# A change to a kernel

A Trainium2 kernel in Tile for eight cores. Each change is traced through the code before it is run; then its result is given, and at the end why.

## The inputs

From the reference program:

~~~python
kernel_name = 'mk_prb_d1_jaxref_r8_6e9a6e'
~~~

The reference program's inputs, by name, type and shape, before any split over the cores:

~~~text
L0_attn_x: bfloat16 [16, 256, 256]
L0_attn_wq: bfloat16 [256, 256]
L0_attn_wk: bfloat16 [256, 256]
L0_attn_wv: bfloat16 [256, 256]
L0_attn_wo: bfloat16 [256, 256]
L0_attn_fq1_w: bfloat16 [16, 16]
L0_attn_fq1_b: bfloat16 [16]
L0_attn_fq2_w: bfloat16 [16, 16]
L0_attn_fq2_b: bfloat16 [16]
L0_attn_fk1_w: bfloat16 [16, 16]
L0_attn_fk1_b: bfloat16 [16]
L0_attn_fk2_w: bfloat16 [16, 16]
L0_attn_fk2_b: bfloat16 [16]
L0_attn_norm_w: bfloat16 [16]
L0_ffn_router_w: bfloat16 [8, 256]
L0_ffn_gate_w: bfloat16 [8, 512, 256]
L0_ffn_up_w: bfloat16 [8, 512, 256]
L0_ffn_down_w: bfloat16 [8, 256, 512]
~~~

## The kernel

This version passes the check below.

~~~python
from contextlib import ExitStack
from concourse import mybir
from concourse.kernels.custom_comms.operand import get_peer_info
from concourse.libnrt import PhysicalAddress
from concourse.replica_groups import logical_to_physical_core_id
BF = mybir.dt.bfloat16
F32 = mybir.dt.float32
ALU = mybir.AluOpType
ACTF = mybir.ActivationFunctionType
AX = mybir.AxisListType
ENG = mybir.EngineType
ALL = ("core_a", "core_b", "hbm")
GROUPS = [list(range(8))]
CAP = 128
WIN = 76
def input_shard_spec():
    return {
        "L0_attn_x": (ALL, None, None),
        "L0_ffn_gate_w": (ALL, None, None),
        "L0_ffn_up_w": (ALL, None, None),
        "L0_ffn_down_w": (ALL, None, None),
    }
def kernel(tc, ins, outs):
    nc = tc.nc
    V, S, G, T = nc.vector, nc.scalar, nc.gpsimd, nc.tensor
    x, out = ins["L0_attn_x"], outs[0]
    with tc.sbuf_pool(name="cst", bufs=1) as cp, tc.sbuf_pool(name="rot", bufs=2) as rp, tc.psum_pool(
        name="ps", bufs=4
    ) as pp, ExitStack() as es:
        order = es.enter_context(ExitStack())
        order.enter_context(tc.manual_schedule(engines={ENG.PE, ENG.DVE, ENG.Activation, ENG.Pool, ENG.SP}))
        def mm(shape, dt=F32):
            return pp.tile(shape, dt, name="mm", tag="mm", bufs=7)
        def sb(name, shape, dt=BF):
            return cp.tile(shape, dt, name=name)
        gw = sb("gw", [128, 4, 256])
        uw = sb("uw", [128, 4, 256])
        dw = sb("dw", [128, 2, 512])
        xs = sb("xs", [128, 4, 256])
        wn = sb("wn", [128, 4, 2, 256])
        fw = sb("fw", [16, 4, 16])
        fb = sb("fb", [16, 5])
        rw = sb("rw", [8, 256])
        nc.sync.dma_start(
            out=xs[:].rearrange("p (b s) d -> p b s d", b=2), in_=x[:, :, :].rearrange("b (s p) d -> p b s d", p=128)
        )
        S.dma_start(out=uw[:], in_=ins["L0_ffn_up_w"][0].rearrange("(a p) h -> p a h", p=128))
        nc.sync.dma_start(out=gw[:], in_=ins["L0_ffn_gate_w"][0].rearrange("(a p) h -> p a h", p=128))
        nc.sync.dma_start(out=rw[:], in_=ins["L0_ffn_router_w"][:, :])
        for i, n in enumerate(["fq1", "fq2", "fk1", "fk2"]):
            nc.sync.dma_start(out=fw[:, i, :], in_=ins[f"L0_attn_{n}_w"][:, :])
        for i, n in ((2, "wv"), (1, "wk"), (0, "wq"), (3, "wo")):
            (nc.sync if i == 3 else S).dma_start(
                out=wn[:, i], in_=ins[f"L0_attn_{n}"][:, :].rearrange("(a p) d -> p a d", p=128)
            )
        oall = [sb(f"oall{i}", [128, 8, 256]) for i in range(8)]
        ones = sb("ones", [128, 128])
        ident = sb("ident", [128, 128])
        rep = sb("rep", [16, 128])
        bd = sb("bd", [128, 128])
        bdq = sb("bdq", [128, 128])
        cmask = sb("cmask", [128, 64])
        upper = sb("upper", [128, 128])
        em4 = sb("em4", [128, 4], F32)
        emask = sb("emask", [128, 2], F32)
        lmask = sb("lmask", [128, 8, 8])
        mhalf = sb("mhalf", [128, 32], F32)
        slot = sb("slot", [128, CAP, 8])
        pslot = sb("pslot", [CAP, 1], F32)
        nupper = sb("nupper", [128, 128])
        last = sb("last", [1, 8])
        hot = sb("hot", [128, 4, CAP, 8])
        V.memset(ones[:], 1.0)
        V.memset(mhalf[:], -0.5)
        V.memset(em4[:], 1.0)
        V.memset(last[:], CAP - 1.0)
        V.memset(lmask[:], 1.0)
        for t in (2, 3):
            V.memset(oall[t][:], 0.0)
        def asel(o, i, pat, op, base, cm):
            G.affine_select(out=o, in_=i, pattern=pat, compare_op=op, fill=0.0, base=base, channel_multiplier=cm)
        asel(ident[:], ones[:], [[1, 128]], ALU.is_equal, 0, -1)
        G.dma_start(out=dw[:], in_=ins["L0_ffn_down_w"][0].rearrange("(a p) h -> p a h", p=128))
        for i, n in enumerate(["fq1_b", "fq2_b", "fk1_b", "fk2_b", "norm_w"]):
            G.dma_start(out=fb[:, i : i + 1], in_=ins[f"L0_attn_{n}"][:].unsqueeze(1))
        asel(rep[:], ones[0:16, :], [[0, 8], [1, 16]], ALU.is_equal, 0, -1)
        asel(bd[:], ones[:], [[-16, 8], [0, 16]], ALU.is_ge, 0, 1)
        asel(bd[:], bd[:], [[16, 8], [0, 16]], ALU.is_ge, 15, -1)
        def late_constants():
            asel(lmask[:], lmask[:], [[1, 8], [-1, 8]], ALU.is_gt, 0, 0)
            G.iota(slot[:], pattern=[[1, CAP], [0, 8]], base=1, channel_multiplier=0, allow_small_or_imprecise_dtypes=True)
            asel(upper[:], ones[:], [[1, 128]], ALU.is_gt, 0, -1)
            G.tensor_scalar_mul(nupper[:], upper[:], -1.0)
            for a in range(2):
                G.memset(vb[a * 64 : a * 64 + 64, :, :, 1 - a, :], 0.0)
            for t in range(2):
                G.memset(hot[:, t:4:2, slice(0, CAP - WIN) if t else slice(WIN, CAP)], 0.0)
            asel(em4[:], em4[:], [[-32, 4]], ALU.is_ge, 0, 1)
            asel(em4[:], em4[:], [[32, 4]], ALU.is_ge, 15, -1)
            G.iota(pslot[:], pattern=[[0, 1]], base=1, channel_multiplier=1, allow_small_or_imprecise_dtypes=True)
            for a in range(2):
                asel(cmask[a * 64 : a * 64 + 64, :], ones[a * 64 : a * 64 + 64, 0:64], [[1, 64]], ALU.is_ge, 0, -1)
        gum = sb("gum", [128, 4, 512])
        dm = sb("dm", [128, 4, 256])
        gua = sb("gua", [128, 8, 4, 512])
        da = sb("da", [128, 8, 4, 256])
        osb = sb("osb", [128, 4, 256])
        most = sb("most", [16, 1], F32)
        mosts = sb("mosts", [16, 8, 1], F32)
        def busy(n):
            ps = mm([128, 128])
            for _ in range(n):
                T.matmul(ps[:], lhsT=ones[:], rhs=ones[:], start=True, stop=True)
        st = sb("st", [128, 4, 6], F32)
        mv = sb("mv", [128, 4, 2], F32)
        rs = sb("rs", [128, 4], F32)
        nm = sb("nm", [128, 4], F32)
        nr = sb("nr", [128, 4], F32)
        xn = sb("xn", [128, 4, 256])
        xT = sb("xT", [128, 2, 512])
        xnT = sb("xnT", [128, 2, 512])
        rwT = sb("rwT", [128, 2, 8])
        nmsw = sb("nmsw", [128, 4, 8], F32)
        lg = sb("lg", [128, 4, 8], F32)
        pr = sb("pr", [128, 4, 8], F32)
        wk = sb("wk", [128, 4, 8], F32)
        wkb = sb("wkb", [128, 4, 8])
        keep = sb("keep", [128, 4, 8])
        slots = sb("slots", [128, 4, 8])
        mx = sb("mx", [128, 4], F32)
        sm = sb("sm", [128, 4], F32)
        gt = sb("gt", [128, 4, 8, 8])
        eq = sb("eq", [128, 4, 8, 8])
        ahead = sb("ahead", [128, 4, 8, 8], F32)
        def transposed(dst, src, eng):
            for k in range(2):
                ps = mm([128, 512], BF)
                for t in range(4):
                    T.transpose(ps[:, t * 128 : t * 128 + 128], src[:, t, k * 128 : k * 128 + 128], ident[:])
                eng[k](dst[:, k, :], ps[:])
        busy(22)
        for t in range(4):
            V.bn_stats(st[:, t, :], xs[:, t, :])
        for t in range(4):
            V.bn_aggr(mv[:, t, :], st[:, t, :])
        V.tensor_scalar_add(rs[:], mv[:, :, 1], 1e-5)
        G.tensor_tensor(out=rs[:], in0=rs[:], in1=mhalf[:, 0:4], op=ALU.pow)
        V.tensor_scalar_mul(nm[:], mv[:, :, 0], -1.0)
        transposed(xT, xs, (S.copy, V.tensor_copy))
        for w, src in enumerate((gw, uw)):
            for k in range(2):
                ps = mm([128, 512], BF)
                for a in range(4):
                    T.transpose(ps[:, a * 128 : a * 128 + 128], src[:, a, k * 128 : k * 128 + 128], ident[:])
                (V.tensor_copy if k else S.copy)(gum[:, w * 2 + k, :], ps[:])
        for c in range(2):
            ps = mm([128, 2, 256], BF)
            for a in range(2):
                for k in range(2):
                    T.transpose(
                        ps[:, a, k * 128 : k * 128 + 128],
                        dw[:, k, (2 * c + a) * 128 : (2 * c + a) * 128 + 128],
                        ident[:],
                    )
            (V.tensor_copy if c else S.copy)(dm[:, 2 * c : 2 * c + 2, :], ps[:])
        cc = es.enter_context(
            tc.collective(
                replica_groups=GROUPS, shared_outs=[gua[:], da[:], mosts[:]] + [o[:] for o in oall], sems=11
            )
        )
        def gather(dst, src, sem):
            i = cc.remote_dma_broadcast_einops(dst, src, remote_sem=sem, repeat="R p f -> S p R f")
            cc.wait_inc(sem, i, acquire=[dst])
        gather(gua[:].rearrange("p r a f -> p r (a f)"), gum[:].rearrange("p a f -> p (a f)"), cc.sems[0])
        gather(da[:].rearrange("p r a f -> p r (a f)"), dm[:].rearrange("p a f -> p (a f)"), cc.sems[1])
        ps = mm([128, 2, 8], BF)
        for k in range(2):
            T.transpose(ps[:, k, :], rw[:, k * 128 : k * 128 + 128], ident[0:8, 0:8])
        V.tensor_copy(rwT[:], ps[:])
        busy(6)
        V.tensor_tensor(out=nr[:], in0=nm[:], in1=rs[:], op=ALU.mult)
        psw = mm([128, 8])
        for k in range(2):
            T.matmul(psw[:], lhsT=ones[:], rhs=rwT[:, k], start=k == 0, stop=k == 1)
        psl = mm([128, 4, 8])
        for t in range(4):
            for k in range(2):
                T.matmul(psl[:, t], lhsT=xT[:, k, t * 128 : t * 128 + 128], rhs=rwT[:, k], start=k == 0, stop=k == 1)
        def wide(a):
            return a.unsqueeze(2).broadcast_to([128, 4, 8])
        def center():
            V.tensor_tensor(
                out=nmsw[:], in0=wide(nm[:]), in1=psw[:].unsqueeze(1).broadcast_to([128, 4, 8]), op=ALU.mult
            )
            V.tensor_tensor(out=lg[:], in0=psl[:], in1=nmsw[:], op=ALU.add)
        def choose(b):
            ts = slice(2 * b, 2 * b + 2)
            p, g, q = pr[:, ts], gt[:, ts], eq[:, ts]
            pj = p.unsqueeze(2).broadcast_to([128, 2, 8, 8])
            pe = p.unsqueeze(3).broadcast_to([128, 2, 8, 8])
            lm = lmask[:].unsqueeze(1).broadcast_to([128, 2, 8, 8])
            return [
                lambda: V.tensor_tensor(out=q, in0=pj, in1=pe, op=ALU.is_equal),
                lambda: V.tensor_tensor(out=g, in0=pj, in1=pe, op=ALU.is_gt),
                lambda: V.tensor_tensor(out=q, in0=q, in1=lm, op=ALU.mult),
                lambda: V.tensor_tensor(out=g, in0=g, in1=q, op=ALU.add),
                lambda: V.tensor_tensor(out=ahead[:, ts], in0=g, in1=pj, op=ALU.mult),
                lambda: V.tensor_reduce(out=wk[:, ts], in_=ahead[:, ts], axis=AX.X, op=ALU.add),
                lambda: V.tensor_single_scalar(keep[:, ts], wk[:, ts], 0.9, op=ALU.is_le),
                lambda: enlist(b),
                lambda: V.tensor_tensor(out=wkb[:, ts], in0=keep[:, ts], in1=p, op=ALU.mult),
            ]
        def enlist(b):
            ps = mm([128, 2, 8])
            T.matmul(ps[:, 0], lhsT=upper[:], rhs=keep[:, 2 * b], start=True, stop=True)
            T.matmul(ps[:, 1], lhsT=nupper[:], rhs=keep[:, 2 * b + 1], start=True, stop=False)
            T.matmul(ps[:, 1], lhsT=ones[0:1, :], rhs=last[:], start=False, stop=True)
            ts = slice(2 * b, 2 * b + 2)
            V.scalar_tensor_tensor(slots[:, ts], ps[:], 1.0, keep[:, ts], op0=ALU.add, op1=ALU.mult)
        slotT = sb("slotT", [16, 2, 128])
        rows = [nc.dram_tensor(f"slot_rows{b}", [16, 128], BF) for b in range(2)]
        every = sb("every", [CAP, 2, 16, 128])
        def tell(b):
            ps = mm([16, 128], BF)
            T.transpose(ps[:], slots[:, 2 * b : 2 * b + 2].rearrange("p t e -> p (t e)"), ident[:])
            V.tensor_copy(slotT[:, b], ps[:])
            nc.sync.dma_start(out=rows[b][:, :], in_=slotT[:, b])
            nc.sync.dma_start(out=every[:, b], in_=rows[b][:, :].unsqueeze(0).broadcast_to([CAP, 16, 128]))
        chain = iter(
            [
                center,
                lambda: V.tensor_tensor(out=lg[:], in0=lg[:], in1=wide(rs[:]), op=ALU.mult),
                lambda: V.tensor_reduce(out=mx[:], in_=lg[:], axis=AX.X, op=ALU.max),
                lambda: V.tensor_tensor(out=lg[:], in0=lg[:], in1=wide(mx[:]), op=ALU.subtract),
                lambda: S.activation(pr[:], lg[:], ACTF.Exp),
                lambda: V.tensor_reduce(out=sm[:], in_=pr[:], axis=AX.X, op=ALU.add),
                lambda: V.reciprocal(sm[:], sm[:]),
                lambda: V.tensor_tensor(out=pr[:], in0=pr[:], in1=wide(sm[:]), op=ALU.mult),
                *choose(0),
                *choose(1),
            ]
        )
        def router(n):
            for _ in range(n):
                next(chain)()
        frep = sb("frep", [16, 4, 8, 16])
        fbd = sb("fbd", [128, 4, 128])
        bias = sb("bias", [128, 5], F32)
        wt = sb("wt", [128, 5, 2, 256])
        wot = sb("wot", [128, 2, 256])
        q = sb("q", [128, 2, 512])
        kk = sb("kk", [128, 2, 512])
        qeo = sb("qeo", [128, 2, 2, 512])
        kt = sb("kt", [128, 4, 256])
        def fold(i, copy=S.copy):
            wi, f = ((0, 0), (0, 1), (1, 2), (1, 3), (2, None))[i]
            ps = mm([128, 2, 256])
            for k in range(2):
                for g in range(2):
                    T.matmul(
                        ps[:, k, g * 128 : g * 128 + 128],
                        lhsT=wn[:, wi, g, k * 128 : k * 128 + 128],
                        rhs=ident[:] if f is None else fbd[:, f],
                        start=True,
                        stop=True,
                    )
            copy(wt[:, i], ps[:])
        def project(dst, b, g):
            pa, pb = mm([128, 512]), mm([128, 512])
            for pt, i in ((pa, b), (pb, b + 1)):
                for k in range(2):
                    T.matmul(
                        pt[:],
                        lhsT=wt[:, i, k, g * 128 : g * 128 + 128],
                        rhs=xnT[:, k, :],
                        start=k == 0,
                        stop=k == 1,
                    )
            t1 = rp.tile([128, 512], BF, name="t1")
            S.activation(t1[:], pa[:], ACTF.Identity, bias=bias[:, b : b + 1])
            V.scalar_tensor_tensor(dst[:, g], pb[:], bias[:, b + 1 : b + 2], t1[:], op0=ALU.add, op1=ALU.mult)
        def values(t):
            ps = mm([128, 16, 16])
            for k in range(2):
                T.matmul(ps[:], lhsT=xnT[:, k, t * 128 : t * 128 + 128], rhs=wt[:, 4, k], start=k == 0, stop=k == 1)
            S.copy(vb[0:64, t, :, 0, :], ps[0:64])
            S.copy(vb[64:128, t, :, 1, :], ps[64:128])
        over = sb("over", [1, 1], mybir.dt.int32)
        def longest():
            ps = mm([16, 4, 8])
            for t in range(4):
                T.matmul(ps[:, t], lhsT=ones[:, 0:16], rhs=keep[:, t], start=True, stop=True)
            cnt = sb("cnt", [16, 4, 8], F32)
            pair = sb("pair", [16, 2, 8], F32)
            one_, two_ = sb("one_", [16, 1], F32), sb("two_", [16, 1], F32)
            V.tensor_copy(cnt[:], ps[:])
            V.tensor_tensor(out=pair[:], in0=cnt[:, 0:4:2], in1=cnt[:, 1:4:2], op=ALU.add)
            V.tensor_reduce(out=one_[:], in_=cnt[:], axis=AX.XY, op=ALU.max)
            V.tensor_reduce(out=two_[:], in_=pair[:], axis=AX.XY, op=ALU.max)
            V.scalar_tensor_tensor(most[:], one_[:], float(CAP - WIN), two_[:], op0=ALU.add, op1=ALU.max)
            gather(mosts[:], most[:], cc.sems[10])
        def overflow():
            V.tensor_reduce(out=over[:], in_=mosts[0:1], axis=AX.XY, op=ALU.max)
        spread = sb("spread", [CAP, 4, 8, 128])
        xe = sb("xe", [128, 2, 8, 2, CAP])
        ws = sb("ws", [CAP, 2, 8], F32)
        def window(t):
            return slice(CAP - WIN, CAP) if t % 2 else slice(0, WIN)
        def mark(t):
            w = window(t)
            V.tensor_tensor(
                out=hot[:, t, w],
                in0=slot[:, w],
                in1=slots[:, t].unsqueeze(1).broadcast_to([128, WIN, 8]),
                op=ALU.is_equal,
            )
        def route_x(b, e0):
            ps = mm([128, 2, 2, CAP])
            for e in range(2):
                for k in range(2):
                    for t in range(2):
                        w = window(t)
                        T.matmul(
                            ps[:, e, k, w],
                            lhsT=xn[:, 2 * b + t, k * 128 : k * 128 + 128],
                            rhs=hot[:, 2 * b + t, w, e0 + e],
                            start=e == 0 and k == 0 and t == 0,
                            stop=t == 1,
                            skip_group_check=True,
                        )
            (V.tensor_copy if e0 % 4 else S.copy)(xe[:, b, e0 : e0 + 2], ps[:])
        def route_w(b):
            ps = mm([CAP, 8])
            for e in range(8):
                for t in range(2):
                    T.matmul(
                        ps[:, e : e + 1],
                        lhsT=hot[:, 2 * b + t, :, e],
                        rhs=wkb[:, 2 * b + t, e : e + 1],
                        start=t == 0,
                        stop=t == 1,
                    )
            V.tensor_copy(ws[:, b], ps[:])
        def route_y(b):
            V.tensor_scalar(
                spread[:, 2 * b : 2 * b + 2].rearrange("p t e c -> p (t e) c"),
                every[:, b],
                pslot[:],
                None,
                op0=ALU.is_equal,
            )
        oT = sb("oT", [128, 2, 512])
        kvs = sb("kvs", [128, 2, 2, 3, 128])
        sT = sb("sT", [128, 2, 4, 2, 2, 2, 64])
        def states(b):
            for g in range(2):
                ps = mm([128, 3, 8, 16])
                for j in range(3):
                    for i in range(j + 1):
                        t, a = 2 * b + i // 2, i % 2
                        T.matmul(
                            ps[:, j],
                            lhsT=kt[:, t, g * 128 : g * 128 + 128],
                            rhs=vb[:, t, g * 8 : g * 8 + 8, a, :],
                            start=i == 0,
                            stop=i == j,
                        )
                V.tensor_tensor(
                    out=kvs[:, b, g],
                    in0=ps[:].rearrange("p j h e -> p j (h e)"),
                    in1=bd[:].unsqueeze(1).broadcast_to([128, 3, 128]),
                    op=ALU.mult,
                )
        def scores(b, half):
            pss = {r: mm([128, 2, 2, 2, 64]) for r in (2 * half, 2 * half + 1)}
            for tt in range(2):
                for g in range(2):
                    for a in range(2):
                        c0 = (2 * b + tt) * 128 + a * 64
                        for r in pss:
                            T.matmul(
                                pss[r][a * 64 : a * 64 + 64, tt, g],
                                lhsT=kk[r * 32 : r * 32 + 32, g, c0 : c0 + 64],
                                rhs=qeo[r * 32 : r * 32 + 32, g, :, c0 : c0 + 64],
                                start=True,
                                stop=True,
                            )
            for r in pss:
                V.tensor_tensor(
                    out=sT[:, b, r].rearrange("p a b c f -> p (a b c) f"),
                    in0=pss[r][:].rearrange("p a b c f -> p (a b c) f"),
                    in1=cmask[:].unsqueeze(1).broadcast_to([128, 8, 64]),
                    op=ALU.mult,
                )
        def heads(b):
            po = mm([128, 2, 16, 16])
            for tt in range(2):
                rows = po[tt * 64 : tt * 64 + 64]
                t = 2 * b + tt
                first = True
                for a in range(2):
                    j = 2 * tt + a
                    if j == 0:
                        continue
                    for g in range(2):
                        c0 = t * 128 + a * 64
                        T.matmul(
                            rows[:, a, g * 8 : g * 8 + 8],
                            lhsT=q[:, g, c0 : c0 + 64],
                            rhs=kvs[:, b, g, j - 1],
                            start=first,
                            stop=False,
                            skip_group_check=True,
                        )
                        first = False
                for h in range(16):
                    p, par = h // 2, h % 2
                    T.matmul(
                        rows[:, :, h, :],
                        lhsT=sT[:, b, p % 4, tt, p // 4, par, :],
                        rhs=vb[:, t, h],
                        start=False,
                        stop=h == 15,
                        skip_group_check=True,
                    )
            sq = rp.tile([128, 32, 16], F32, name="sq")
            ob = rp.tile([128, 32, 16], F32, name="ob")
            ms = rp.tile([128, 32], F32, name="ms")
            on = rp.tile([128, 2, 256], BF, name="on")
            pv = po[:].rearrange("p a h e -> p (a h) e")
            S.activation(sq[:], pv, ACTF.Square, scale=0.25)
            S.copy(ob[:], pv)
            V.tensor_reduce(out=ms[:], in_=sq[:], axis=AX.X, op=ALU.add)
            V.tensor_scalar_add(ms[:], ms[:], 1e-5)
            G.tensor_tensor(out=ms[:], in0=ms[:], in1=mhalf[:], op=ALU.pow)
            G.tensor_tensor(
                out=on[:].rearrange("p a (h e) -> p (a h) e", e=16),
                in0=ob[:],
                in1=ms[:].unsqueeze(2).broadcast_to([128, 32, 16]),
                op=ALU.mult,
            )
            return on
        def turn(b, on):
            ps = mm([128, 2, 2, 128], BF)
            for k in range(2):
                for a in range(2):
                    T.transpose(ps[:, k, a], on[:, a, k * 128 : k * 128 + 128], ident[:])
            for k in range(2):
                dst = oT[:, k, b * 256 : b * 256 + 256].rearrange("p (t a c) -> p a t c", t=2, a=2)
                V.tensor_copy(dst, ps[:, k].rearrange("p a (t c) -> p a t c", t=2))
        def hidden(e, xin):
            pg, pu = mm([128, 4, CAP]), mm([128, 4, CAP])
            for pt, o in ((pg, 0), (pu, 2)):
                for i in range(4):
                    for k in range(2):
                        T.matmul(
                            pt[:, i],
                            lhsT=gua[:, e, o + k, i * 128 : i * 128 + 128],
                            rhs=xin[:, k],
                            start=k == 0,
                            stop=k == 1,
                        )
            sg = rp.tile([128, 4, CAP], BF, name="sg")
            h = rp.tile([128, 4, CAP], BF, name="h", bufs=5)
            S.activation(sg[:], pg[:], ACTF.Silu)
            V.tensor_tensor(out=h[:], in0=pu[:], in1=sg[:], op=ALU.mult)
            return h
        def down(b, e, h):
            py = mm([CAP, 256])
            for i in range(4):
                T.matmul(py[:], lhsT=h[:, i], rhs=da[:, e, i], start=i == 0, stop=i == 3)
            y = rp.tile([CAP, 256], BF, name="y", bufs=5)
            S.activation(y[:], py[:], ACTF.Copy, scale=ws[:, b, e : e + 1])
            return y
        def scatter(b, e, y, acc):
            for t in range(2):
                T.matmul(
                    acc[:, t],
                    lhsT=spread[:, 2 * b + t, e],
                    rhs=y[:],
                    start=e == 0 and t == 0,
                    stop=e == 7,
                    skip_group_check=True,
                )
        def experts(b, after=()):
            acc = pp.tile([128, 2, 256], F32, name="acc", tag="acc", bufs=1)
            hs, ys = {}, {}
            back, lag = (3, 5) if b == 0 else (1, 2)
            for i in range(8 + lag):
                if i < 8:
                    hs[i] = hidden(i, xe[:, b, i])
                if 0 <= i - back < 8:
                    ys[i - back] = down(b, i - back, hs[i - back])
                if 0 <= i - lag:
                    scatter(b, i - lag, ys[i - lag], acc)
                for at, fn in after:
                    if at == i:
                        fn(acc)
            return acc
        def silu_table():
            one = sb("one", [1, 1], F32)
            S.activation(one[:], ones[0:1, 0:1], ACTF.Silu)
        def center_x(t):
            if t in (1, 2):
                S.activation(xn[:, t], xs[:, t], ACTF.Identity, bias=nr[:, t : t + 1], scale=rs[:, t : t + 1])
            else:
                G.tensor_scalar(xn[:, t], xs[:, t], nm[:, t : t + 1], rs[:, t : t + 1], op0=ALU.add, op1=ALU.mult)
        def queries(g):
            project(q, 0, g)
        def split_queries(g):
            for par in range(2):
                G.tensor_scalar_mul(qeo[:, g, par], q[:, g], emask[:, par : par + 1])
        def keys(t, copy):
            ps = mm([128, 2, 256], BF)
            for d in range(2):
                for g in range(2):
                    c0 = (t + d) * 128
                    T.transpose(ps[:, d, g * 128 : g * 128 + 128], kk[:, g, c0 : c0 + 128], ident[:])
            copy(kt[:, t : t + 2], ps[:])
        vb = sb("vb", [128, 4, 16, 2, 16])
        for t in (3, 2, 1, 0):
            center_x(t)
        S.copy(frep[:], fw[:].unsqueeze(2).broadcast_to([16, 4, 8, 16]))
        G.tensor_scalar_mul(bdq[:], bd[:], 0.25)
        late_constants()
        busy(4)
        router(1)
        router(3)
        psf = mm([128, 4, 128])
        for i in range(4):
            T.matmul(psf[:, i], lhsT=frep[:, i].rearrange("p a b -> p (a b)"), rhs=rep[:], start=True, stop=True)
        psb = mm([128, 5])
        T.matmul(psb[:], lhsT=rep[:], rhs=fb[:], start=True, stop=True)
        router(1)
        silu_table()
        transposed(xnT, xn, (V.tensor_copy, V.tensor_copy))
        V.tensor_tensor(
            out=fbd[:, 1:4], in0=psf[:, 1:4], in1=bd[:].unsqueeze(1).broadcast_to([128, 3, 128]), op=ALU.mult
        )
        router(1)
        V.tensor_copy(bias[:], psb[:])
        router(1)
        V.tensor_tensor(out=fbd[:, 0], in0=psf[:, 0], in1=bdq[:], op=ALU.mult)
        router(1)
        V.tensor_scalar_mul(bias[:, 0:1], bias[:, 0:1], 0.25)
        busy(6)
        fold(2)
        fold(3, V.tensor_copy)
        fold(4)
        fold(0)
        fold(1)
        router(5)
        project(kk, 2, 0)
        router(1)
        values(0)
        router(1)
        values(1)
        project(kk, 2, 1)
        router(1)
        mark(0)
        router(1)
        mark(1)
        queries(0)
        tell(0)
        values(2)
        values(3)
        queries(1)
        keys(0, S.copy)
        V.tensor_reduce(out=emask[:, 0:1], in_=em4[:], axis=AX.X, op=ALU.add)
        V.tensor_scalar(emask[:, 1:2], emask[:, 0:1], -1.0, 1.0, op0=ALU.mult, op1=ALU.add)
        split_queries(0)
        split_queries(1)
        for e in range(0, 8, 2):
            route_x(0, e)
        route_w(0)
        keys(2, V.tensor_copy)
        def weights_o():
            ps = mm([128, 2, 256], BF)
            for k in range(2):
                for o in range(2):
                    T.transpose(ps[:, k, o * 128 : o * 128 + 128], wn[:, 3, o, k * 128 : k * 128 + 128], ident[:])
            S.activation(wot[:], ps[:], ACTF.Copy, scale=bias[:, 4:5])
        on = {}
        def attend(b):
            on[b] = heads(b)
        ov = out[:, :, :].rearrange("(r b) (s p) d -> p b r s d", r=8, p=128)
        def project_out(b, acc, first):
            for t in range(2):
                for k in range(2):
                    T.matmul(
                        acc[:, t],
                        lhsT=oT[:, k, (2 * b + t) * 128 : (2 * b + t) * 128 + 128],
                        rhs=wot[:, k],
                        start=first and k == 0 and t == 0,
                        stop=False,
                        skip_group_check=True,
                    )
                T.matmul(
                    acc[:, t], lhsT=ident[:], rhs=xs[:, 2 * b + t], start=False, stop=first, skip_group_check=True
                )
        part = sb("part", [128, 2, 256], F32)
        def finish_first():
            ps = mm([128, 2, 256])
            project_out(0, ps, True)
            V.tensor_tensor(out=osb[:, 0:2], in0=ps[:], in1=part[:], op=ALU.add)
            for t in range(2):
                send(t, t)
        def store(t, o):
            for r in range(2):
                nc.sync.dma_start(
                    out=ov[:, t // 2, 4 * r : 4 * r + 4, t % 2], in_=oall[o][:, 4 * r : 4 * r + 4]
                )
        def send(t, o):
            gather(oall[o][:], osb[:, t], cc.sems[2 + o])
            store(t, o)
        def send_to_first(ts):
            def route(arm, r):
                node = arm.node_id_4
                at = arm.logical - arm.logical % 8
                src = PhysicalAddress.from_phys(logical_to_physical_core_id(at + r, node), node_id=node)
                dst = PhysicalAddress.from_phys(logical_to_physical_core_id(at, node), node_id=node)
                return get_peer_info(src, dst)
            for arm in tc.SwitchCoreId([ENG.Pool]):
                me = arm.logical % 8
                peer = route(arm, me)
                for t in ts:
                    cc.remote_dma(
                        oall[t][:, me],
                        osb[:, t],
                        remote_sem=cc.sems[2 + t],
                        pid=peer.peer_pid,
                        routing_id=peer.peer_routing_id,
                        dma_engine_mask=peer.peer_dma_mask,
                    )
                if me == 0:
                    for t in ts:
                        n = sum(route(arm, r).peer_dma_mask.bit_count() for r in range(8))
                        cc.wait_inc(cc.sems[2 + t], n, acquire=[oall[t][:]])
            for t in ts:
                store(t, t)
        acc = experts(
            0,
            (
                (0, lambda _: states(0)),
                (0, lambda _: router(3)),
                (1, lambda _: scores(0, 0)),
                (1, lambda _: router(4)),
                (2, lambda _: router(1)),
                (2, lambda _: scores(0, 1)),
                (3, lambda _: router(1)),
                (3, lambda _: route_y(0)),
                (3, lambda _: attend(0)),
                (3, lambda _: tell(1)),
                (4, lambda _: mark(2)),
                (4, lambda _: states(1)),
                (5, lambda _: mark(3)),
                (6, lambda _: route_x(1, 0)),
                (6, lambda _: scores(1, 0)),
                (7, lambda _: route_x(1, 2)),
                (8, lambda _: scores(1, 1)),
                (8, lambda _: route_w(1)),
                (9, lambda _: attend(1)),
                (9, lambda _: route_x(1, 4)),
            ),
        )
        S.copy(part[:], acc[:])
        acc = experts(
            1,
            (
                (0, lambda _: route_x(1, 6)),
                (0, lambda _: weights_o()),
                (1, lambda _: route_y(1)),
                (2, lambda _: turn(0, on[0])),
                (2, lambda _: longest()),
                (3, lambda _: finish_first()),
                (4, lambda _: turn(1, on[1])),
                (5, lambda acc: project_out(1, acc, False)),
                (6, lambda _: overflow()),
            ),
        )
        V.tensor_copy(osb[:, 2], acc[:, 0])
        S.copy(osb[:, 3], acc[:, 1])
        rv = nc.values_load(over[:], min_val=0, max_val=256, skip_runtime_bounds_check_because="a list counts 256 tokens")
        order.close()
        send_to_first((2, 3))
        with tc.If(rv > CAP):
            wkf = sb("wkf", [128, 4, 8], F32)
            total = sb("total", [128, 2, 256], F32)
            V.tensor_tensor(out=wkf[:], in0=keep[:], in1=pr[:], op=ALU.mult)
            for b in range(2):
                for t in range(2):
                    at = 2 * b + t
                    for e in range(8):
                        h = hidden(e, xnT[:, :, at * 128 : at * 128 + 128])
                        py = mm([128, 256])
                        for i in range(4):
                            T.matmul(py[:], lhsT=h[:, i], rhs=da[:, e, i], start=i == 0, stop=i == 3)
                        w = wkf[:, at, e : e + 1]
                        if e:
                            V.scalar_tensor_tensor(total[:, t], py[:], w, total[:, t], op0=ALU.mult, op1=ALU.add)
                        else:
                            V.tensor_scalar(total[:, t], py[:], w, None, op0=ALU.mult)
                ps = mm([128, 2, 256])
                project_out(b, ps, True)
                V.tensor_tensor(out=osb[:, 2 * b : 2 * b + 2], in0=ps[:], in1=total[:], op=ALU.add)
            for t in range(4):
                send(t, 4 + t)
~~~

## The check

Each version is built for the chip and then run in the instruction-level simulator with its race detector on. The run must end, and the outputs must be finite and agree with the reference within bounds. A version can fail by a data race, a semaphore race, a deadlock, NaN or inf, wrong values, a read of memory that it has not written, or a refusal by the build. The simulator fills memory that was never written with NaN and refuses most reads of bytes that still belong to an earlier tile. Tile gives a tile its slot at its first write; tiles of one tag take their slots in the order in which the code first writes them, while other ready work may be reordered; a deadlock over slots is found when the kernel is built.

## Change 1, to the kernel above

~~~diff
--- before.py
+++ after.py
@@ -1,3 +1,4 @@
+import math
 from contextlib import ExitStack
 from concourse import mybir
 from concourse.kernels.custom_comms.operand import get_peer_info
@@ -65,6 +66,9 @@
         emask = sb("emask", [128, 2], F32)
         lmask = sb("lmask", [128, 8, 8])
         mhalf = sb("mhalf", [128, 32], F32)
+        euler = sb("euler", [128, 4, 8], F32)
+        vb = sb("vb", [128, 4, 16, 2, 16])
+        one = sb("one", [1, 1], F32)
         slot = sb("slot", [128, CAP, 8])
         pslot = sb("pslot", [CAP, 1], F32)
         nupper = sb("nupper", [128, 128])
@@ -72,6 +76,14 @@
         hot = sb("hot", [128, 4, CAP, 8])
         V.memset(ones[:], 1.0)
         V.memset(mhalf[:], -0.5)
+        V.memset(euler[:], math.e)
+        S.activation(one[:], ones[0:1, 0:1], ACTF.Silu)
+        S.activation(
+            vb[:].rearrange("p t h a e -> p (t h a e)").rearrange("p (c d) -> p c d", d=128),
+            ones[:].unsqueeze(1).broadcast_to([128, 16, 128]),
+            ACTF.Copy,
+            scale=0.0,
+        )
         V.memset(em4[:], 1.0)
         V.memset(last[:], CAP - 1.0)
         V.memset(lmask[:], 1.0)
@@ -87,12 +99,9 @@
         asel(bd[:], ones[:], [[-16, 8], [0, 16]], ALU.is_ge, 0, 1)
         asel(bd[:], bd[:], [[16, 8], [0, 16]], ALU.is_ge, 15, -1)
         def late_constants():
-            asel(lmask[:], lmask[:], [[1, 8], [-1, 8]], ALU.is_gt, 0, 0)
             G.iota(slot[:], pattern=[[1, CAP], [0, 8]], base=1, channel_multiplier=0, allow_small_or_imprecise_dtypes=True)
             asel(upper[:], ones[:], [[1, 128]], ALU.is_gt, 0, -1)
             G.tensor_scalar_mul(nupper[:], upper[:], -1.0)
-            for a in range(2):
-                G.memset(vb[a * 64 : a * 64 + 64, :, :, 1 - a, :], 0.0)
             for t in range(2):
                 G.memset(hot[:, t:4:2, slice(0, CAP - WIN) if t else slice(WIN, CAP)], 0.0)
             asel(em4[:], em4[:], [[-32, 4]], ALU.is_ge, 0, 1)
@@ -163,6 +172,8 @@
                         ident[:],
                     )
             (V.tensor_copy if c else S.copy)(dm[:, 2 * c : 2 * c + 2, :], ps[:])
+        G.tensor_scalar_mul(bdq[:], bd[:], 0.25)
+        asel(lmask[:], lmask[:], [[1, 8], [-1, 8]], ALU.is_gt, 0, 0)
         cc = es.enter_context(
             tc.collective(
                 replica_groups=GROUPS, shared_outs=[gua[:], da[:], mosts[:]] + [o[:] for o in oall], sems=11
@@ -232,7 +243,7 @@
                 lambda: V.tensor_tensor(out=lg[:], in0=lg[:], in1=wide(rs[:]), op=ALU.mult),
                 lambda: V.tensor_reduce(out=mx[:], in_=lg[:], axis=AX.X, op=ALU.max),
                 lambda: V.tensor_tensor(out=lg[:], in0=lg[:], in1=wide(mx[:]), op=ALU.subtract),
-                lambda: S.activation(pr[:], lg[:], ACTF.Exp),
+                lambda: G.tensor_tensor(out=pr[:], in0=euler[:], in1=lg[:], op=ALU.pow),
                 lambda: V.tensor_reduce(out=sm[:], in_=pr[:], axis=AX.X, op=ALU.add),
                 lambda: V.reciprocal(sm[:], sm[:]),
                 lambda: V.tensor_tensor(out=pr[:], in0=pr[:], in1=wide(sm[:]), op=ALU.mult),
@@ -423,7 +434,7 @@
                         stop=h == 15,
                         skip_group_check=True,
                     )
-            sq = rp.tile([128, 32, 16], F32, name="sq")
+            sq = rp.tile([128, 32, 16], F32, name="sq", bufs=1)
             ob = rp.tile([128, 32, 16], F32, name="ob")
             ms = rp.tile([128, 32], F32, name="ms")
             on = rp.tile([128, 2, 256], BF, name="on")
@@ -497,9 +508,6 @@
                     if at == i:
                         fn(acc)
             return acc
-        def silu_table():
-            one = sb("one", [1, 1], F32)
-            S.activation(one[:], ones[0:1, 0:1], ACTF.Silu)
         def center_x(t):
             if t in (1, 2):
                 S.activation(xn[:, t], xs[:, t], ACTF.Identity, bias=nr[:, t : t + 1], scale=rs[:, t : t + 1])
@@ -509,7 +517,7 @@
             project(q, 0, g)
         def split_queries(g):
             for par in range(2):
-                G.tensor_scalar_mul(qeo[:, g, par], q[:, g], emask[:, par : par + 1])
+                (G if par else V).tensor_scalar_mul(qeo[:, g, par], q[:, g], emask[:, par : par + 1])
         def keys(t, copy):
             ps = mm([128, 2, 256], BF)
             for d in range(2):
@@ -517,14 +525,11 @@
                     c0 = (t + d) * 128
                     T.transpose(ps[:, d, g * 128 : g * 128 + 128], kk[:, g, c0 : c0 + 128], ident[:])
             copy(kt[:, t : t + 2], ps[:])
-        vb = sb("vb", [128, 4, 16, 2, 16])
         for t in (3, 2, 1, 0):
             center_x(t)
-        S.copy(frep[:], fw[:].unsqueeze(2).broadcast_to([16, 4, 8, 16]))
-        G.tensor_scalar_mul(bdq[:], bd[:], 0.25)
-        late_constants()
-        busy(4)
+        fold(4)
         router(1)
+        V.tensor_copy(frep[:], fw[:].unsqueeze(2).broadcast_to([16, 4, 8, 16]))
         router(3)
         psf = mm([128, 4, 128])
         for i in range(4):
@@ -532,47 +537,46 @@
         psb = mm([128, 5])
         T.matmul(psb[:], lhsT=rep[:], rhs=fb[:], start=True, stop=True)
         router(1)
-        silu_table()
-        transposed(xnT, xn, (V.tensor_copy, V.tensor_copy))
+        late_constants()
         V.tensor_tensor(
             out=fbd[:, 1:4], in0=psf[:, 1:4], in1=bd[:].unsqueeze(1).broadcast_to([128, 3, 128]), op=ALU.mult
         )
+        V.tensor_tensor(out=fbd[:, 0], in0=psf[:, 0], in1=bdq[:], op=ALU.mult)
+        transposed(xnT, xn, (V.tensor_copy, V.tensor_copy))
+        busy(4)
+        fold(2)
+        fold(3)
         router(1)
         V.tensor_copy(bias[:], psb[:])
         router(1)
-        V.tensor_tensor(out=fbd[:, 0], in0=psf[:, 0], in1=bdq[:], op=ALU.mult)
+        V.tensor_scalar_mul(bias[:, 0:1], bias[:, 0:1], 0.25)
         router(1)
-        V.tensor_scalar_mul(bias[:, 0:1], bias[:, 0:1], 0.25)
-        busy(6)
-        fold(2)
-        fold(3, V.tensor_copy)
-        fold(4)
         fold(0)
         fold(1)
-        router(5)
+        values(0)
+        values(1)
+        router(2)
         project(kk, 2, 0)
+        router(3)
+        project(kk, 2, 1)
+        values(2)
+        values(3)
         router(1)
-        values(0)
-        router(1)
-        values(1)
-        project(kk, 2, 1)
+        queries(0)
         router(1)
         mark(0)
         router(1)
         mark(1)
-        queries(0)
+        queries(1)
         tell(0)
-        values(2)
-        values(3)
-        queries(1)
-        keys(0, S.copy)
         V.tensor_reduce(out=emask[:, 0:1], in_=em4[:], axis=AX.X, op=ALU.add)
         V.tensor_scalar(emask[:, 1:2], emask[:, 0:1], -1.0, 1.0, op0=ALU.mult, op1=ALU.add)
         split_queries(0)
-        split_queries(1)
+        keys(0, S.copy)
         for e in range(0, 8, 2):
             route_x(0, e)
         route_w(0)
+        split_queries(1)
         keys(2, V.tensor_copy)
         def weights_o():
             ps = mm([128, 2, 256], BF)
~~~

### Trace

1. The diff, in order.
- `import math`: a name for the constant.
- `euler`, `vb`, `one`: pool `cst` tiles. `vb` and `one` are moved up; `euler` [128,4,8] F32 is new (128 bytes a partition).
- New early writes: memset of `euler`, a Silu on `one`, and an ACT Copy with `scale=0.0` into `vb`.
- `late_constants` loses the `lmask` select and the two `vb` memsets.
- The `bdq` scaling and `lmask` select move to before the collective.
- The Exp in `chain` becomes `G.tensor_tensor(..., op=ALU.pow)` from `euler` and `lg` into `pr`.
- `sq` gets `bufs=1`.
- `silu_table` and the late `vb = sb(...)` go.
- `split_queries` puts par 0 on Vector.
- The middle section is reordered: `fold`, `values`, `project`, `queries`, `keys`, `late_constants`, `frep`, and the `router(n)` calls that advance `chain`.

2. `vb` zeroing. `vb` holds 4*16*2*16 = 2048 elements per partition, viewed as 16 x 128. The input is `ones[:].unsqueeze(1).broadcast_to([128, 16, 128])`, the same shape. ACT computes func(scale*in + bias) = 0 from finite ones, and `V.memset(ones[:], 1.0)` precedes it. Later `S.copy(vb[0:64, t, :, 0, :], ps[0:64])` overwrites one block on the same tile, with a tracked write-after-write. The other block keeps its zero, as the removed memsets had it.

3. The pow. `euler` and `lg` are both F32 in SBUF, so Pool touches no PSUM. `lg` has had its maximum subtracted, so e**lg lies in (0, 1]. The bytes of `euler` are written by `V.memset(euler[:], math.e)` long before. Does Pool order stall it? In the new order `router(1)` (pow) precedes `late_constants()`, and its input comes from the subtract in `router(3)`, which needs nothing in `late_constants`. No cycle is formed there.

4. Moved constants. `lmask` is memset on Vector before the moved select, and `choose` reads it much later. `bdq` is scaled after both `bd` selects and read at `fbd[:, 0]`. `fbd[:, 0]` is now written before `fold(0)`, which reads it. `fold(4)` uses `ident` because its `f` is None, so it needs no `fbd`. `fold(2)` and `fold(3)` read `fbd[:, 2]` and `fbd[:, 3]`, written just above.

5. `values` and `project`. `values(0)` needs `wt[:, 4]` (from `fold(4)`) and `xnT`, both earlier. `project(kk, 2, 0)` needs `wt[:, 2]`, `wt[:, 3]` and `bias`; `queries` needs `wt[:, 0]`, `wt[:, 1]` and the scaled `bias[:, 0:1]`. All are written above their reads. `keys(0)` reads `kk`, complete by then.

6. The moved `router` calls must still deliver each chain element before its consumer. The chain has 8 entries, then 9 for `choose(0)`, then 9 for `choose(1)`: 26 in all. Entry 14 is the `wk` reduce, 15 `keep`, 16 `enlist(0)`, 17 `wkb[:, 0:2]`; entries 18 to 26 repeat this for b = 1.

7. The count before the change: 1, 3, 1, 1, 1, 1 give 8; `router(5)` gives 13; then 14, 15 and 16, with three `router(1)` calls before `mark(0)`. The fourth gives 17 before `mark(1)`. The experts hooks add 3 + 4 + 1 + 1 = 9, reaching 26 exactly.

8. The count after: 1, 3, 1 (pow, entry 5), then three `router(1)` calls reach 8. `router(2)` reaches 10 and `router(3)` reaches 13. The next `router(1)` runs 14, then `queries(0)`, then `router(1)` runs 15, then `mark(0)`. Of the three single calls before `mark(0)`, one was among the removed lines (`values(0)`, `router(1)`, `values(1)`, `project(kk, 2, 1)`), and 2 + 3 only replace the old 5. So one advance is missing.

9. What does `mark(0)` then read? `in1=slots[:, t].unsqueeze(1).broadcast_to([128, WIN, 8])` with t = 0. The only writer of `slots` is `V.scalar_tensor_tensor(slots[:, ts], ps[:], ...)` in `enlist`, entry 16, which runs in the `router(1)` after `mark(0)`. Both instructions are on Vector, and `manual_schedule` names DVE. In any case dependencies follow traced order: a read traced before the write cannot wait for it. `slots` is a `bufs=1` tile with no memset, so at `mark(0)` it has had no write at all. `mark(1)` comes after `enlist(0)` and is fine, as is `tell(0)`.

10. The same slip reappears downstream. `route_w(0)` reads `wkb[:, 0:2]` at count 16, but entry 17 runs only in the first experts hook. The hooks end at 25, so entry 26 never runs and `route_w(1)` reads `wkb[:, 2:4]` with no write anywhere. Entry 25, `enlist(1)`, still runs before `tell(1)` and `mark(2)`.

11. Remaining places. `sq` with `bufs=1`: the second `heads` writes it on ACT after the first one's Vector reduce, which is traced earlier, so the slot frees. In `split_queries`, the par 0 multiply on Vector reads SBUF `q` and `emask`, which is written just above; the Trainium skill allows an F32 [P, 1] pointer scalar on Vector. The `frep` copy on Vector reads `fw`, loaded by DMA, and precedes the `psf` matmuls.

12. Weighing. The earliest fault is `mark(0)` reading `slots[:, 0]` before any instruction has written the tile. It holds on every schedule, since traced order places the read first. If the read ran, the NaN fill would spoil the comparison into `hot`; the unwritten `wkb` would follow into `ws`. A build-time complaint about a tile with no slot is conceivable, but the underlying event is still an unwritten read. The forecast is failure by a read of memory never written.

Verdict before the run: it reads memory that it has not written, or goes out of bounds (chance of passing: 3 in 100).

### Result

The version read memory that it had not written, or went out of bounds.

~~~text
concourse.bass_interp.WorkerFailure: Worker process crashed during simulation: 1 (exit code 1), 2 (exit code 1), 3 (exit code 1), 4 (exit code 1), 5 (exit code 1), 6 (exit code 1), 7 (exit code 1), 8 (exit code 1)
Worker 1 raised RuntimeError: Attempt to read data for sbuf tensor slots_194 (id: 63) accessed memory that's uninitialized
(The other workers' errors are in this exception's `raised`, and on stderr.)
~~~

## Trying a fix

Steps 8 and 9 found this fault: `slots_194` (id 63) is the tile `slots`, which `mark(0)` reads before `enlist(0)`. A repair must supply the missing `chain` advance before `mark(0)`; that one place also restores the `wkb` writes of step 10.

~~~diff
--- before.py
+++ after.py
@@ -564,5 +564,5 @@
         router(1)
         queries(0)
-        router(1)
+        router(2)
         mark(0)
         router(1)
~~~

With `router(2)` the count is 16 at `mark(0)` and 17 after the next call, so `slots` and `wkb[:, 0:2]` are written before their readers. The hooks add 9 and reach 26, which covers `wkb[:, 2:4]`. `enlist(0)` reads `upper`, `nupper` and `last`, all written above. The remaining risk is a fault in the reordered middle section or in the Pool `pow` that the crash hid, and it looks small. Chance of passing: 92 in 100.

The patched version passed the check.

The run confirms that the added advance removes the unwritten read and that nothing else in the change fails the check; the patched version was not run on a chip. The patch cures the fault. It adds one missing entry, gives up no part of the change, and leaves the rest of the reordered section alone.

## Why change 1 failed

The rule, from the code and the message, is that a read traced before the first write of its bytes has nothing to wait for. Each `router(n)` call takes the next n entries of `chain`, so the position of the calls decides that order. Before the change, `router(5)` and three single calls brought the count to 16 ahead of `mark(0)`.

A chip would be harmed too (not run): by the code, the first token tile would be routed by stale bytes, and `wkb[:, 2:4]` would never be written.

The trace in hindsight. The forecast was right, and for the right cause. Steps 8 and 9 decided it, and both hold by recount: 15 entries run before `mark(0)`, and `enlist(0)` is entry 16. Step 10 also holds by recount, since 16 plus the nine advances of the hooks is 25. The failing run stopped earlier, so no run shows that second fault by itself. The patched version has neither, since it reaches 17 before `route_w(0)` and 26 before `route_w(1)`. The message settles step 12's doubt: the build let the read through and the simulator caught it.

To carry over. When a change rearranges calls that advance a shared iterator of instructions, recount the entry reached at each consumer, and check that the total still exhausts the list.
